# A change to a kernel

A Trainium2 kernel in raw Bass. Each change is traced through the code before it is run; then its result is given, and at the end why.

## The inputs

From the reference program:

~~~python
kernel_name = 'mk_adaln_ffn_d2_seqx_r8_7a10b1'
~~~

The reference program's inputs, by name, type and shape:

~~~text
x: float32 [128, 32, 128]
cond_8: float32 [128, 8]
L0_cond_W_base: float32 [128, 128]
L0_cond_b_base: float32 [128]
L0_cond_As: float32 [8, 16, 128]
L0_cond_Bs: float32 [8, 128, 16]
L0_ffn_weight: float32 [128, 128]
L0_ffn_gamma: float32 [128]
L0_ffn_beta: float32 [128]
L1_cond_skill_gate: float32 [8, 128, 512]
L1_cond_skill_up: float32 [8, 128, 512]
L1_cond_skill_down: float32 [8, 512, 128]
L1_cond_shared_gate: float32 [128, 512]
L1_cond_shared_up: float32 [128, 512]
L1_cond_shared_down: float32 [512, 128]
L1_ffn_w_gate: float32 [384, 128]
L1_ffn_w_up: float32 [384, 128]
L1_ffn_w_down: float32 [128, 384]
~~~

## The kernel

This version passes the check below. Parts that the changes do not touch are left out, as marked.

~~~python
from contextlib import ExitStack
import concourse.bass as bass
from concourse import mybir
F32 = mybir.dt.float32
F32R = mybir.dt.float32r
BF16 = mybir.dt.bfloat16
I32 = mybir.dt.int32
I16 = mybir.dt.int16
U16 = mybir.dt.uint16
U32 = mybir.dt.uint32
ALU = mybir.AluOpType
ACT = mybir.ActivationFunctionType
X = mybir.AxisListType.X
XY = mybir.AxisListType.XY
ADD, SUB, MUL = ALU.add, ALU.subtract, ALU.mult
T = 32
E = 8
SL = 8
NT = 39
NM = 36
NSLOT = SL * NT
XR = 4
DW = 136
RM = 12582912.0
J0 = 2
class Waits:
    def __init__(self, e):
        self.e, self.passed = e, {}
    def wait_ge(self, sem, n):
        if n > self.passed.get(sem.name, 0):
            self.e.wait_ge(sem, n)
            self.passed[sem.name] = n
def program(nc, x, cond, Wb, bb, As, Bs, fw, gamma, beta, sg, su, sd, hg, hu, hd, wg, wu, wd, out):
    ctx = ExitStack()
    with ctx:
        base = 16512
        off = [base]
        def at(name, shape, dt, o=None):
            n = 2 if dt in (BF16, I16, U16) else 4
            for d in shape[1:]:
                n *= d
            n = (n + 31) // 32 * 32
            if o is None:
                o = off[0]
                off[0] += n
            assert o + n <= 229344, (name, o + n)
            return nc.alloc_sbuf_tensor_at(name, shape, dt, offset=o)
        def sem(name):
            return ctx.enter_context(nc.semaphore(name))
        ps = ctx.enter_context(nc.psum_tensor("ps", [128, 4096], F32))
        bank = [ps[:, 512 * i:512 * i + 512] for i in range(8)]
        X1 = at("X1", [128, T, 128], F32)
        WT = at("WT", [128, 2, 2, 512], F32R, base)
        identF = at("identF", [128, 128], F32)
        WQ = at("WQ", [128, 9, 128], F32)
        S = at("S", [128, 192], F32)
# ... lines 57 to 61 left out
        WD = at("WD", [128, 2, E * 512], F32R)
        Wr = at("Wr", [128, 3, 2, 2, 512], F32R)
        RX = off[0]
        XT = at("XT", [128, 2, T, 128], F32R)
        C = at("C", [128, T * DW], F32)
        RH = off[0]
# ... lines 68 to 71 left out
        RQ = off[0]
# ... lines 73 to 75 left out
        RS = off[0]
        SHh = [at(f"SHh{m}", [128, 512], F32R) for m in range(2)]
        SHl = [at(f"SHl{m}", [128, 512], F32R) for m in range(2)]
        SD = at("SD", [128, 2, 512], F32R)
# ... lines 80 to 86 left out
        xTh = at("xTh", [128, 3, 512], F32R)
        xTl = at("xTl", [128, 3, 512], F32R)
        hs = at("hs", [128, 2, 512], F32)
# ... lines 90 to 112 left out
        ST = at("ST", [128, 2, 8], F32)
        KC = at("KC", [128, 8], F32)
        assert off[0] <= RH
        off[0] = RH
        wst = at("wst", [128, 4, 2, 512], F32R)
        WbTh = at("WbTh", [128, 128], F32R)
        WbTl = at("WbTl", [128, 128], F32R)
        AsTh = at("AsTh", [128, 128], F32R)
        AsTl = at("AsTl", [128, 128], F32R)
        BT = at("BT", [128, 128], F32)
# ... lines 123 to 126 left out
        xnT = at("xnT", [128, T * 128], F32, RQ)
# ... lines 128 to 131 left out
        U = at("U", [128, 3, 4096], F32, R1 + 49152)
        G = at("G", [128, 3, 4096], F32, RH)
        tS = at("tS", [128, 4, 1024], F32, R1)
        U_i = at("U_i", [128, 3, 4096], I16, R1)
        UA = at("UA", [128, 12, 1024], I16, R1 + 16384)
# ... lines 137 to 140 left out
        xscr = nc.dram_tensor("xscr", (128, T * 128), F32, kind="Internal").ap()
        wscr = nc.dram_tensor("wscr", (E * 128, 2048), F32, kind="Internal").ap()
        s_cond, s_as, s_wb, s_bs = sem("s_cond"), sem("s_as"), sem("s_wb"), sem("s_bs")
        s_x = [sem(f"s_x{i}") for i in range(5)]
        s_rows, s_fw, s_wq = sem("s_rows"), sem("s_fw"), sem("s_wq")
        s_stg = [sem(f"s_stg{i}") for i in range(8)]
        s_wst = [sem(f"s_wst{i}") for i in range(4)]
        s_wr = [sem(f"s_wr{i}") for i in range(3)]
        s_wz = [sem(f"s_wz{i}") for i in range(NT - NM)]
        s_xs = [sem(f"s_xs{i}") for i in range(2)]
        s_xr, s_ob = sem("s_xr"), sem("s_ob")
        k_const, d_const = sem("k_const"), sem("d_const")
        p_xt, p_wt, p_rows, p_hid, p_z, p_var, p_rst, p_route, p_w2 = (
            sem(n) for n in ("p_xt", "p_wt", "p_rows", "p_hid", "p_z", "p_var", "p_rst", "p_route", "p_w2"))
        a_exp, a_xh, a_wt, a_rows, a_sq, a_zg, a_beta, a_whi = (
            sem(n) for n in ("a_exp", "a_xh", "a_wt", "a_rows", "a_sq", "a_zg", "a_beta", "a_whi"))
        d_xl, d_wt, d_rows, d_hid, d_var, d_xn, d_mx1 = (
            sem(n) for n in ("d_xl", "d_wt", "d_rows", "d_hid", "d_var", "d_xn", "d_mx1"))
        d_rt, d_w2, d_hot, d_absw, d_place, d_parts, d_tern, d_ord, d_et = (
            sem(n) for n in ("d_rt", "d_w2", "d_hot", "d_absw", "d_place", "d_parts", "d_tern", "d_ord", "d_et"))
        k_tab, d_tab, p_tab = sem("k_tab"), sem("d_tab"), sem("p_tab")
        k_wlo, k_rst = sem("k_wlo"), sem("k_rst")
# ... lines 163 to 181 left out
        QSC, XSC, XIV, XPQ = 1, 2, 3, 4
        GSC, GIV, GIX, GPQ, GPR, USC, UIV, UIX = range(5, 13)
        YSC, YIV, YIX, OUS, OUR, OSC, ORC, OIX = range(13, 21)
        RMC, ONE = S4[:, 36:37], S4[0:1, 40:41]
        A0, A1, AZ, AV, AR = (bank[0], bank[1]), bank[2], bank[3], bank[4], (bank[5], bank[7])
        BG, BU, BY, BX = (bank[0], bank[1]), (bank[2], bank[3]), (bank[4], bank[5]), (bank[6], bank[7])
        NG, NR, HK = 2 * E, 2 * E + 3, 4 * J0
        IOTA, PART, TRI0, IDENT, TRI, CTR, HALVES, MEAN, PLACES = 3, 4, 5, 6, 7, 8, 9, 10, 11
        SPLITS = (0, 2, 2, 3, 3, 2, 2, 2, 0, 3, 0, 0)
        LARGEST = {10: 0, 12: 1, 14: 2, 18: 3, 22: 4, 26: 5, 30: 6, 33: 7}
        WDS = {8: (0,), 10: (1, 2), 11: (3, 4)}
        WTURN = (20, 22, 24)
        WHY = "made from the slots' rows alone"
        def on_pool(m):
            return m < 4 or (HK <= m <= 29 and m % 2 == 0)
        def low_at(m):
            return (k_shl if on_pool(m) else d_shl), sum(on_pool(x) == on_pool(m) for x in range(m + 1))
        def cols(j):
            return slice(512 * j, 512 * j + 512)
        def both(A, b=0):
            return A[:, 2 * b:2 * b + 2, :].rearrange("p u n -> p (u n)")
        def wide_c(A):
            return A.rearrange("p (t b) -> p t b", t=4)
        def group(j):
            return C[:, 4 * DW * j:4 * DW * (j + 1)].rearrange("p (t b) -> p t b", t=4)[:, :, 0:128]
        def spot(r):
            return C[:, bass.ds(r, T, step=DW)]
        def place(n):
            return (n if n < HK else n + 2) % 4
        def half(q, h):
            return slice(256 * (q % 2) + 128 * h, 256 * (q % 2) + 128 * h + 128)
        def pair(i):
            return i % 2 if i < NM else 1
        def x_half(a, j):
            return XT[:, a, 4 * j:4 * j + 4, :].rearrange("p t b -> p (t b)")
        SX, IX, SU, IU, SG_, IG, SGQ, S2, I2, S3, I3, SXQ, SGR, TMP, MXC, MXG, MXU, MX2, MX3, RC = range(44, 64)
        GM, UM, G2M, OM = 66, 78, 90, 104
        def col(k):
            return S[:, k:k + 1]
        def slot(s):
            return ps[:, 1024 * s:1024 * s + 1024]
        def sloti(s):
            return slot(s).bitcast(I32)
        def pc(p):
            return slice(1024 * p, 1024 * p + 1024)
        HALF = {"": slice(0, 1024), "a": slice(0, 512), "b": slice(512, 1024)}
        ORDER = [(q, jp) for jp in range(4) for q in range(3)]
        PIECE = [4 * q + jp for q, jp in ORDER]
        POOLED = (3, 6, 9)
# ... lines 231 to 233 left out
        PE_ORDER = "u0 u1 gt u2 gsp u3 u4 u5 u6 u7 u8 u9 u10 u11 ut usp".split()
        ACT_ORDER = ("e0 e1 e2 q0 e3 s0 e4 q1 e5 s1 q2 e6 s2 e7 s3 e8 q4 e9 s4 e10 q5 e11 s5 q7 s6 q8 s7 q10 s8 A4 s9 A7 "
                     "s10 q11 A2 s11a A10 s11b A5 A1 A9 A8 A3 A6 A0 Q0 Q1 Q2 Q3 Q4 Q5 Q6 Q7 Q8 Q9 Q10 A11 Q11").split()
        DVE_ORDER = ("gtop gsc r2 r1 r3 r0 y0 m0 r5 r4 y1 r6 m1 y2 r8 r7 r9 y4 r10 r11 um y5 utop m2 usc m4 y7 m3 m5 y8 m7 "
                     "m6 m8 y10 m10 y11b y11a m9 m11a m11b").split()
        POOL_ORDER = "q6 t0 q3 t1 t2 q9 t3 t4 y3 t5 t6 t7 y6 t8 t9 t10 y9 t11a t11b v0 v1 v2 v3 v4 v5 v6 v7 v8 v9 v10 v11".split()
        OF = {0: 2, 1: 3, 2: 2, 4: 3, 5: 2, 7: 1, 8: 3, 10: 2, 11: 0}
        def nth(order, step):
            return sum(k[0] == step[0] and k[1:2].isdigit() for k in order[:order.index(step) + 1])
        def pooled_nth(step):
            return sum(k[0] == step[0] and int(k[1:]) in POOLED for k in POOL_ORDER[:POOL_ORDER.index(step) + 1] if k[1:].isdigit())
        def part(j, a_, b_):
            return ps[:, 1536 * (j % 2):1536 * (j % 2) + 1536].bitcast(I32).rearrange("p (q n) -> p q n", q=3)[:, :, 128 * a_:128 * b_]
        PARTS = [(0, 1, 2, 3, 4), (0, 2, 4)] + 6 * [(0, 4)]
        OPARTS = [sum(len(x) - 1 for x in PARTS[:j + 1]) for j in range(8)]
        def o_part(j, t):
            return (OPARTS[j - 1] if j else 0) + sum(x <= t for x in PARTS[j][:-1])
        def home(j, t):
            return bank[0 if (j, t // 2) == (7, 1) else 6 + j % 2]
        block = ctx.enter_context(nc.Block())
        @block.tensor
        def _(e):
            w = Waits(e)
            def turn(o_, i_):
                return e.transpose(o_, i_, identF[:, :])
            def mm(o_, l, r, start=True, stop=True):
                return e.matmul(o_, l, r, start=start, stop=stop, skip_group_check=True)
            def busy(k, B, w_, x_):
                for _ in range(k):
                    mm(B, w_, x_)
            def turn_max(k, B, src):
                w.wait_ge(d_col, k + 1)
                turn(B[0:1, 0:128], src).then_inc(p_max, 1)
            def spread_max(k, B):
                w.wait_ge(d_top, k + 1)
                mm(B[:, 128:129], ONE.broadcast_to([1, 128]), S4[0:1, 41 + k:42 + k]).then_inc(p_max, 1)
            w.wait_ge(d_w2, 1)
            w.wait_ge(k_const, IDENT)
            turn(bank[6][:, 384:512], w2r[:, :]).then_inc(p_w2, 1)
            def hidden(i):
                b = i % 3
                w.wait_ge(a_xh, i + 1)
                w.wait_ge(d_wt, 1)
                if i >= 1:
                    w.wait_ge(d_hid, i)
                mm(A1, AsTh[:, :], xTh[:, b, :], True, False)
                mm(A1, AsTl[:, :], xTh[:, b, :], False, False)
                w.wait_ge(d_xl, i + 1)
                mm(A1, AsTh[:, :], xTl[:, b, :], False, True).then_inc(p_hid, 1)
            for n in range(12):
                i = n
                if i < 8:
                    w.wait_ge(s_x[0 if i == 0 else (i + 2) // 2], 16)
                    if i >= 2:
                        w.wait_ge(d_xl, i - 1)
                    for t in range(4):
                        last = turn(A0[i % 2][:, 128 * t:128 * t + 128], X1[:, 4 * i + t, :])
                    last.then_inc(p_xt, 1)
                if n == 0:
                    w.wait_ge(s_as, 16)
                    turn(bank[7][:, 128:256], asr[:, :]).then_inc(p_wt, 1)
                if n == 1:
                    w.wait_ge(s_wb, 16)
                    w.wait_ge(k_const, CTR)
                    mm(bank[5][:, 0:128], wbr[:, :], ctr[:, :]).then_inc(p_wt, 1)
                if n == 2:
# ... lines 300 to 302 left out
                    for k in range(3):
                        last = mm(AZ[:, k:k + 1], grow[0:1, k, :], ONE)
                    last.then_inc(p_rows, 1)
                    w.wait_ge(s_bs, 16)
                    mm(AV[:, 0:128], bsr[:, :], ctr[:, :]).then_inc(p_rows, 1)
                    w.wait_ge(d_rows, 2)
                    mm(AZ[:, 8:9], ctr[:, :], S[:, 143:144]).then_inc(p_rows, 1)
                i = n - 2
                if 0 <= i < 8:
                    b = i % 3
                    w.wait_ge(a_wt, 2)
                    w.wait_ge(a_rows, 2)
                    if i >= 1:
                        w.wait_ge(a_zg, i)
                    mm(AZ, WbTh[:, :], xTh[:, b, :], True, False)
                    w.wait_ge(d_wt, 2)
                    mm(AZ, WbTl[:, :], xTh[:, b, :], False, False)
                    mm(AZ, WbTh[:, :], xTl[:, b, :], False, False)
                    w.wait_ge(d_hid, i + 1)
                    mm(AZ, BT[:, :], hs[:, i % 2, :], False, True).then_inc(p_z, 1)
                if n == 1:
                    w.wait_ge(d_hot, 1)
                    w.wait_ge(k_const, TRI)
                    mm(bank[6][:, 0:8], tri[:, :], S[:, 64:72])
                    mm(bank[6][:, 8:16], ones[:, :], S[:, 64:72]).then_inc(p_route, 1)
                if n == 4:
                    w.wait_ge(d_absw, 1)
                    mm(bank[6][:, 16:17], ones[:, :], S[:, 10:11]).then_inc(p_route, 1)
                if n == 6:
                    w.wait_ge(d_place, 2)
                    mm(bank[6][0:1, 0:NSLOT], bcF[:, :], Pm[:, :]).then_inc(p_route, 1)
                if n == 8:
                    w.wait_ge(d_parts, 2)
                    w.wait_ge(d_ord, 1)
                    mm(bank[6][:, 18:20], ones[:, :], S[:, 46:48])
                    turn(bank[6][:, 384:512], tpos[:, :]).then_inc(p_route, 1)
                if n != 2 and 0 <= n - 1 < 8:
                    hidden(n - 1)
                i = n - 2
                if 0 <= i < 8:
                    w.wait_ge(a_sq, i + 1)
# ... lines 344 to 346 left out
                    for t in range(4):
                        last = mm(AV[:, t:t + 1], sq[:, i % 2, 128 * t:128 * t + 128], KC[:, 4:5])
                    last.then_inc(p_var, 1)
                i = n - 3
                if 0 <= i < 8:
                    w.wait_ge(k_rst, i + 1)
                    w.wait_ge(d_rows, 3)
                    if i >= 2:
                        w.wait_ge(d_xn, i - 1)
                    for t in range(4):
                        last = mm(AR[i % 2][:, 128 * t:128 * t + 128], ST[:, i % 2, 4 + t:5 + t].broadcast_to([128, 128]), identF[:, :])
                    last.then_inc(p_rst, 1)
            w.wait_ge(a_zg, 8)
            busy(12, bank[2], WbTh[:, :], xTh[:, 0, :])
            turn_max(0, bank[6], S[:, 180:181])
# ... lines 362 to 364 left out
            def shared_up(n):
                j, q, b = n // 4, n % 4, n % 2
                ws = slice(128 * q, 128 * q + 128)
                w.wait_ge(d_xt, j + 1)
                w.wait_ge(k_wlo, NR)
                if n >= 2:
                    w.wait_ge(a_sg, n - 1)
# ... lines 372 to 374 left out
                mm(BG[b], SHl[0][:, ws], x_half(0, j), False, False)
                mm(BG[b], SHh[0][:, ws], x_half(1, j), False, True).then_inc(p_sg, 1)
                if n >= 2:
                    w.wait_ge(d_sh, n - 1)
# ... lines 379 to 381 left out
            def shared_down(m):
                j, q = m // 4, m % 4
                k = 0 if j < J0 else j % 2
                ws = slice(128 * q, 128 * q + 128)
                w.wait_ge(*low_at(m))
                if q == 0 and j == 1:
                    w.wait_ge(a_sy, 1)
                if q == 0 and j >= 4:
                    w.wait_ge(d_sy, j - 3)
                mm(BY[k], SD[:, 0, ws], Hh[:, m % 4, :], q == 0, False)
                mm(BY[k], SD[:, 1, ws], Hh[:, m % 4, :], False, False)
                mm(BY[k], SD[:, 0, ws], Hl[:, m % 4, :], False, q == 3).then_inc(p_sd, 1)
# ... lines 394 to 436 left out
            def down(i):
                b = pair(i)
                w.wait_ge(a_wt2, i + 1)
                Z = BY[b][:, 0:256]
# ... lines 441 to 503 left out
            def products(m, k, s):
                q, jp = ORDER[k]
                wh, wl = WFh[:, 3 * m + q, :], WFl[:, 3 * m + q, :]
                for h in range(2):
                    j, B = 2 * jp + h, bank[2 * s + h]
                    w.wait_ge(*((k_xch, j) if j else (a_xch, 1)))
                    mm(B, wh, XCh[:, cols(j)], True, False)
                    mm(B, wl, XCh[:, cols(j)], False, False)
                    w.wait_ge(*((k_xcl, j // 2) if j in (3, 5, 7) else (d_xcl, (1, 2, 3, 0, 4, 0, 5)[j])))
                    last = mm(B, wh, XCl[:, cols(j)], False, True)
                return last
# ... lines 515 to 557 left out
        def _(e):
            w = Waits(e)
            def cp(o_, i_):
                return e.tensor_copy(o_, i_)
            def tt(o_, a, b, op):
                return e.tensor_tensor(o_, a, b, op)
            def ts(o_, a, s1, s2, op0, op1=ALU.bypass):
                return e.tensor_scalar(o_, a, s1, s2, op0, op1)
            def stt(o_, a, s, b, op0, op1):
                return e.scalar_tensor_tensor(out=o_, in0=a, scalar=s, in1=b, op0=op0, op1=op1)
            def red(o_, i_, op, absv=False):
                return e.tensor_reduce(o_, i_, X, op, apply_absolute_value=absv)
            def low(o_, a, hi):
                return tt(o_, a, hi.bitcast(F32), SUB)
            def top(k, B):
                w.wait_ge(p_max, 2 * k + 1)
                red(S4[0:1, 41 + k:42 + k], B[0:1, 0:128], ALU.max).then_inc(d_top, 1)
            routed = 0
            def step(ins):
                nonlocal routed
                ins.then_inc(d_rt, 1)
                routed += 1
                return routed
# ... lines 581 to 595 left out
            n_max = step(e.max(S[:, 24:32], S[:, 16:24]))
            def narrow(i):
                b = i % 3
                w.wait_ge(a_xh, i + 1)
                if i >= 3:
                    w.wait_ge(p_z, i - 2)
                low(xTl[:, b, :], A0[i % 2], xTh[:, b, :]).then_inc(d_xl, 1)
            def hidden(i):
                w.wait_ge(p_hid, i + 1)
                w.wait_ge(d_w2, 2)
                if i >= 2:
                    w.wait_ge(p_z, i - 1)
                tt(hs[:, i % 2, :].rearrange("p (t b) -> p t b", t=4), A1.rearrange("p (t b) -> p t b", t=4),
                   w2T[:, :].rearrange("p (a b) -> p a b", a=1).broadcast_to([128, 4, 128]), MUL).then_inc(d_hid, 1)
            for n in range(12):
                if n < 8:
                    narrow(n)
                if n == 0:
                    w.wait_ge(a_wt, 1)
                    low(AsTl[:, :], bank[7][:, 128:256], AsTh[:, :]).then_inc(d_wt, 1)
                    w.wait_ge(d_rt, n_max)
                    n_i = step(e.max_index(sidx[:, :], S[:, 24:32], S[:, 16:24]))
# ... lines 618 to 637 left out
                if n == 2:
                    hidden(1)
                    w.wait_ge(p_rows, 1)
                    cp(S[:, 8:10], AZ[:, 0:2]).then_inc(d_rows, 1)
                    cp(S[:, 143:144], AZ[:, 2:3]).then_inc(d_rows, 1)
                    w.wait_ge(a_rows, 2)
                    w.wait_ge(d_rows, 1)
                    tt(KC[:, 6:7], KC[:, 5:6], S[:, 8:9], MUL).then_inc(d_rows, 1)
                    w.wait_ge(p_route, 1)
                    step(cp(S[:, 72:80], bank[6][:, 0:8]))
                    n_ = step(ts(S[:, 80:88], bank[6][:, 8:16], 1.0 / SL, 0.5 - 0.5 / SL, MUL, ADD))
                    w.wait_ge(s_fw, 16)
                    red(S[:, 10:11], fwr[:, :], ADD, True).then_inc(d_absw, 1)
                    w.wait_ge(d_rt, n_)
                    n_ = step(ts(S[:, 80:88], S[:, 80:88], RM, RM, ADD, SUB))
                    w.wait_ge(d_rt, n_)
                    n_ = step(cp(S[:, 88:96], S[:, 80:88]))
                    for i in (1, 2):
                        w.wait_ge(d_rt, n_)
                        n_ = step(tt(S[:, 88 + i:89 + i], S[:, 87 + i:88 + i], S[:, 88 + i:89 + i], ADD))
                if n == 3:
                    w.wait_ge(d_rt, n_)
                    n_ = step(tt(S[:, 95:96], S[:, 94:95], S[:, 95:96], ADD))
                    w.wait_ge(d_rt, n_)
                    n_off = step(tt(S[:, 96:104], S[:, 88:96], S[:, 80:88], SUB))
                    step(cp(etF[0:1, NT:NT + 1], S[0:1, 95:96]))
                    n_et = step(ts(etF[:, 0:NT], iof[0:1, 0:NT], S[0:1, 88:89], None, ALU.is_ge))
                    hidden(2)
                    w.wait_ge(d_rt, n_off)
                    n_off = step(stt(S[:, 96:104], S[:, 96:104], float(SL), S[:, 72:80], MUL, ADD))
                def tile_of(i):
                    nonlocal n_et
                    w.wait_ge(d_rt, n_et)
                    n_et = step(stt(etF[:, 0:NT], iof[0:1, 0:NT], S[0:1, 88 + i:89 + i], etF[:, 0:NT], ALU.is_ge, ADD))
                if n == 4:
                    tile_of(1)
                    w.wait_ge(d_rt, n_off)
                    n_off = step(tt(S[:, 48:56], S[:, 48:56], S[:, 96:104], MUL))
                    hidden(3)
                if n in (5, 6, 7, 8):
                    if n == 5:
                        w.wait_ge(k_const, PART)
                        cp(bcF[:, :], bcI[:, :]).then_inc(d_place, 1)
                        w.wait_ge(d_rt, n_tmp)
                        stt(Pm[:, :], iof[:, :], S[:, 43:44], tmpP[:, :], ALU.is_equal, ADD).then_inc(d_place, 1)
                        w.wait_ge(p_route, 2)
                        n_ = step(ts(S[:, 44:45], bank[6][:, 16:17], 0.7 / 16384, None, MUL))
                    if n == 6:
                        w.wait_ge(d_rt, n_)
                        n_7 = step(tt(tsc[:, :], tpos[:, :], tneg[:, :], ADD))
                        step(tt(tpos[:, :], tpos[:, :], tneg[:, :], SUB))
                        w.wait_ge(d_rt, n_7)
                        red(S[:, 46:47], tsc[:, :], ADD).then_inc(d_parts, 1)
                    if n == 7:
                        w.wait_ge(p_route, 3)
                        cp(ordI[:, :], bank[6][0:1, 0:NSLOT]).then_inc(d_ord, 1)
                    hidden(n - 1)
                if n == 9:
                    w.wait_ge(p_route, 4)
                    n_ = step(ts(S[:, 140:141], bank[6][:, 18:19], 1.0, None, ALU.max))
                    cp(tern[:, :], bank[6][:, 384:512]).then_inc(d_tern, 1)
                    w.wait_ge(d_rt, n_)
                    n_ = step(e.reciprocal(S[:, 141:142], S[:, 140:141]))
                i = n - 4
                if 0 <= i < 8:
                    w.wait_ge(a_beta, i + 1)
                    red(S[:, 184 + i:185 + i], xnT[:, cols(i)], ALU.max, True).then_inc(d_mx1, 1)
                if n == 4:
                    tile_of(2)
                    w.wait_ge(d_rt, n_off)
# ... lines 708 to 760 left out
            def shared_hidden(n):
                w.wait_ge(p_su, n + 1)
                w.wait_ge(a_sg, n + 1)
                if 4 <= n < HK:
                    w.wait_ge(*low_at(n - 4))
                if n >= HK + 4:
                    w.wait_ge(*low_at(n - 4))
                tt(HbS[:, place(n), :], Gb[:, n % 2, :], BU[n % 2], MUL).then_inc(d_sh, 1)
            def shared_low(m):
                w.wait_ge(a_shh, m + 1)
                low(Hl[:, m % 4, :], HbS[:, place(m), :], Hh[:, m % 4, :]).then_inc(d_shl, 1)
            for j in range(13):
# ... lines 773 to 792 left out
                n = j - 4
                if 0 <= n < HK:
                    if n == 0:
                        for k in range(4):
                            w.wait_ge(s_wst[k], 64)
                    shared_hidden(n)
                if 1 <= n <= HK and not on_pool(n - 1):
                    shared_low(n - 1)
            w.wait_ge(d_et, 1)
            tiles = e.value_load(etI[0:1, 0, NT:NT + 1], min_val=0, max_val=NT * 512)
            def hidden_of(i):
                w.wait_ge(p_eu, i + 1)
                if i:
                    w.wait_ge(d_ehl, i)
                w.wait_ge(a_eg, i + 1)
                tt(both(HbS), both(Gb), ps[:, 1024:2048], MUL).then_inc(d_eh, 1)
            def low_of(i):
                w.wait_ge(a_ehh, i + 1)
                low(both(Hl, pair(i)), both(HbS), both(Hh, pair(i))).then_inc(d_ehl, 1)
# ... lines 812 to 826 left out
            def wide(c):
                return c.rearrange("p (q a) -> p q a", a=1).broadcast_to([128, 36, 32])
# ... lines 829 to 893 left out
            def c_low(j):
                if j not in (3, 5, 7):
                    w.wait_ge(*((k_xch, j) if j else (a_xch, 1)))
                    low(XCl[:, cols(j)], C_i[:, cols(j)], XCh[:, cols(j)]).then_inc(d_xcl, 1)
            def largest(k, D, m, there):
                p = PIECE[k]
                w.wait_ge(there, k + 1)
                return red(S[:, m + p:m + p + 1], D[:, pc(p)], ALU.max, True)
            def scale(sc, iv, mx, k):
                w.wait_ge(d_sc, XPQ)
                ts(col(sc), mx, col(SXQ), 1e-12, MUL, ALU.max).then_inc(d_sc, 1)
                w.wait_ge(d_sc, k)
                e.reciprocal(col(iv), col(sc)).then_inc(d_sc, 1)
                w.wait_ge(d_sc, k + 1)
                tt(col(iv), col(iv), col(SX), MUL).then_inc(d_sc, 1)
# ... lines 909 to 1000 left out
        def _(e):
            w = Waits(e)
            def do(o_, i_, func=ACT.Copy, **kw):
                return e.activation(o_, i_, func, **kw)
# ... lines 1005 to 1013 left out
            def down_high(k):
                w.wait_ge(s_stg[k], 64 if k < 3 else 48)
                do(WD[:, 0, cols(k)], wdr[:, k, :]).then_inc(a_wdh, 1)
            for n in range(12):
                if n < 8:
                    w.wait_ge(p_xt, n + 1)
                    if n >= 3:
                        w.wait_ge(p_z, n - 2)
                    do(xTh[:, n % 3, :], A0[n % 2]).then_inc(a_xh, 1)
                if n == 0:
                    w.wait_ge(p_wt, 1)
                    do(AsTh[:, :], bank[7][:, 128:256]).then_inc(a_wt, 1)
                if n == 1:
                    w.wait_ge(p_wt, 2)
                    do(WbTh[:, :], bank[5][:, 0:128]).then_inc(a_wt, 1)
                i = n - 4
                if 0 <= i < 8:
                    w.wait_ge(d_xn, i + 1)
                    do(xnT[:, cols(i)], xnT[:, cols(i)], ACT.Identity, bias=S[:, 9:10]).then_inc(a_beta, 1)
                if n == 2:
                    w.wait_ge(p_rows, 2)
                    do(BT[:, :], AV[:, 0:128]).then_inc(a_rows, 1)
                    w.wait_ge(p_rows, 3)
                    do(KC[:, 5:6], AZ[:, 8:9]).then_inc(a_rows, 1)
                i = n - 2
                if 0 <= i < 8:
                    w.wait_ge(p_z, i + 1)
                    if i >= 2:
                        w.wait_ge(p_var, i - 1)
                    do(sq[:, i % 2, :], AZ, ACT.Square, bias=KC[:, 5:6]).then_inc(a_sq, 1)
                    w.wait_ge(d_rows, 3)
                    do(xnT[:, cols(i)], AZ, ACT.Identity, scale=S[:, 8:9], bias=KC[:, 6:7]).then_inc(a_zg, 1)
                for _ in range(SPLITS[n]):
                    b = split % 8
                    w.wait_ge(s_stg[b], 16 * (split // 8 + 1))
                    if 4 <= split < NG:
                        w.wait_ge(s_wst[split % 4], 16 * (split // 4))
                    hi = wst[:, split % 4, 0, :] if split < NG else SHh[split - NG][:, :] if split < NR - 1 else SD[:, 0, :]
                    do(hi, stg[:, b, :]).then_inc(a_whi, 1)
                    split += 1
                for k in WDS.get(n, ()):
                    down_high(k)
            do(S[:, 11:12], S[:, 13:14], ACT.Gelu_apprx_tanh)
            def shared_gelu(n):
                w.wait_ge(p_sg, n + 1)
                if n >= 2:
                    w.wait_ge(d_sh, n - 1)
                do(Gb[:, n % 2, :], BG[n % 2], ACT.Gelu_apprx_tanh).then_inc(a_sg, 1)
            def shared_high(m):
                w.wait_ge(d_sh, m + 1)
                if 4 <= m < HK or m >= HK + 4:
                    w.wait_ge(p_sd, m - 3)
                do(Hh[:, m % 4, :], HbS[:, place(m), :]).then_inc(a_shh, 1)
            def shared_sum(m):
                w.wait_ge(p_sd, m + 1)
                w.wait_ge(k_zero, 1)
                do(group(m // 4), wide_c(BY[0])).then_inc(a_sy, 1)
            for j in range(14):
                if j < 8:
                    w.wait_ge(d_sc, QSC)
                    do(xnT[:, cols(j)], xnT[:, cols(j)], ACT.Identity, scale=S[:, 183:184], bias=RMC).then_inc(a_q, 1)
                if 3 <= j < 11:
                    i = j - 3
                    w.wait_ge(p_x1t, i + 1)
                    w.wait_ge(k_wlo, NR)
                    do(x_half(0, i), bank[5 + i % 3]).then_inc(a_xt, 1)
                    if i < 3:
                        down_high(5 + i)
                n = j - 4
                if n == 0:
                    for k in range(4):
                        w.wait_ge(s_wst[k], 64)
                if 0 <= n < HK:
                    shared_gelu(n)
                if 1 <= n <= HK:
# ... lines 1089 to 1093 left out
            def gelu_of(i):
                w.wait_ge(p_eg, i + 1)
                w.wait_ge(*((d_eh, i) if i else (d_sh, HK)))
                do(both(Gb), ps[:, 0:1024], ACT.Gelu_apprx_tanh).then_inc(a_eg, 1)
            def high_of(i):
                w.wait_ge(d_eh, i + 1)
                w.wait_ge(*((p_ed, i - 1) if i >= 2 else (p_sd, 2 * i + 6)))
                do(both(Hh, pair(i)), both(HbS)).then_inc(a_ehh, 1)
            def down_weights(i):
                at_ = nc.values_load_multi_w_load_instructions(
                    etI[0:1, 0, i:i + 1], engines=(mybir.EngineType.Activation,), min_val=0, max_val=7 * 512,
                    skip_runtime_bounds_check_because=WHY)[1][0]
                if i < 2:
                    w.wait_ge(p_x1t, 4 * i + 4)
                    w.wait_ge(s_xs[i], 64)
                    w.wait_ge(a_wdh, E)
                    w.wait_ge(k_wdl, E)
                else:
                    w.wait_ge(p_ed, i - 1)
                do(WT[:, i % 2, :, :], WD[:, :, bass.ds(at_, 512)]).then_inc(a_wt2, 1)
# ... lines 1114 to 1146 left out
            def c_round(j):
                if j % 2 == 0:
                    w.wait_ge(d_sc, XIV)
                    do(wide_c(C_i[:, cols(j)]), group(j), ACT.Identity, scale=col(IX)).then_inc(a_ci, 1)
                if j == 0:
                    w.wait_ge(a_ci, 1)
                    do(XCh[:, cols(j)], C_i[:, cols(j)]).then_inc(a_xch, 1)
# ... lines 1154 to 1198 left out
        def _(e):
            w = Waits(e)
            def ts(o_, a, s1, s2, op0=MUL, op1=ADD):
                return e.tensor_scalar(o_, a, s1, s2, op0, op1)
            def low(o_, a, hi):
                return e.tensor_tensor(o_, a, hi.bitcast(F32), SUB)
# ... lines 1205 to 1214 left out
            w.wait_ge(k_const, IDENT)
            ts(ctr[:, :], identF[:, :], 1.0, -1.0 / 128).then_inc(k_const, 1)
            e.memset(KC[:, 0:4], -0.5).then_inc(k_const, 1)
            e.memset(KC[:, 4:5], 1.0 / 128).then_inc(k_const, 1)
            e.iota(vint[:, :], pattern=[[0, NT + 1], [1, SL]], base=128, channel_multiplier=0).then_inc(k_const, 1)
            split = 0
            for n in range(12):
                i = n - 2
                if 0 <= i < 8:
                    w.wait_ge(d_var, i + 1)
                    w.wait_ge(k_const, HALVES)
                    if i >= 2:
                        w.wait_ge(p_rst, i - 1)
                    e.tensor_tensor(ST[:, i % 2, 4:8], ST[:, i % 2, 0:4], KC[:, 0:4], ALU.pow).then_inc(k_rst, 1)
                for _ in range(SPLITS[n]):
                    hi, lo = ((wst[:, split % 4, 0, :], wst[:, split % 4, 1, :]) if split < NG else
                              (SHh[split - NG][:, :], SHl[split - NG][:, :]) if split < NR - 1 else (SD[:, 0, :], SD[:, 1, :]))
                    w.wait_ge(a_whi, split + 1)
                    low(lo, stg[:, split % 8, :], hi).then_inc(k_wlo, 1)
                    split += 1
            w.wait_ge(k_const, PLACES)
# ... lines 1236 to 1241 left out
            def down_low(k):
                w.wait_ge(a_wdh, k + 1)
                low(WD[:, 1, cols(k)], wdr[:, k, :], WD[:, 0, cols(k)]).then_inc(k_wdl, 1)
            for k in range(5):
                down_low(k)
# ... lines 1247 to 1249 left out
            def shared_low(m):
                w.wait_ge(a_shh, m + 1)
                low(Hl[:, m % 4, :], HbS[:, place(m), :], Hh[:, m % 4, :]).then_inc(k_shl, 1)
# ... lines 1253 to 1286 left out
            def c_low(j):
                if j % 2:
                    w.wait_ge(d_sc, XIV)
                    ts(wide_c(C_i[:, cols(j)]), group(j), col(IX), 0.0).then_inc(k_ci, 1)
                if j:
                    w.wait_ge(*((k_ci, j // 2 + 1) if j % 2 else (a_ci, j // 2 + 1)))
                    ts(XCh[:, cols(j)], C_i[:, cols(j)], 1.0, 0.0).then_inc(k_xch, 1)
                if j in (3, 5, 7):
                    ts(group(j), wide_c(C_i[:, cols(j)]), 1.0, 0.0).then_inc(k_cf, 1)
                    w.wait_ge(k_xch, j)
                    w.wait_ge(k_cf, j // 2)
                    low(wide_c(XCl[:, cols(j)]), group(j), wide_c(XCh[:, cols(j)])).then_inc(k_xcl, 1)
# ... lines 1299 to 1335 left out
        def _(e):
            w = Waits(e)
            for k, (a_, b_) in enumerate(((0, 4), (4, 8), (8, 16), (16, 24), (24, 32))):
                e.dma_start(X1[:, a_:b_, :], x[:, a_:b_, :]).then_inc(s_x[k], 16)
            for k, v in enumerate((gamma, beta, bb)):
                e.dma_start(grow[0:1, k, :], v.rearrange("(a n) -> a n", a=1)).then_inc(s_rows, 16)
            def staged(n):
                if n < NG:
                    e.dma_start(stg[:, n % 8, :], (sg, su)[n % 2][n // 2]).then_inc(s_stg[n % 8], 16)
                elif n < NR - 1:
                    e.dma_start(stg[:, n % 8, :], (hg, hu)[n - NG]).then_inc(s_stg[n % 8], 16)
                else:
                    e.dma_start(stg[:, n % 8, :].rearrange("p (c h) -> p c h", c=4),
                                hd.rearrange("(c p) h -> p c h", p=128)).then_inc(s_stg[n % 8], 16)
# ... lines 1350 to 1353 left out
            for n in range(NR):
                w.wait_ge(k_wlo, n + 1)
                if n < NG:
                    e.dma_start(wscr[128 * (n // 2):128 * (n // 2) + 128, 1024 * (n % 2):1024 * (n % 2) + 1024],
                                wst[:, n % 4, :, :].bitcast(F32).rearrange("p a h -> p (a h)")).then_inc(s_wst[n % 4], 16)
                if n + 8 < NR:
                    staged(n + 8)
                for k in {11: (0,), 12: (1,), 13: (2,), 14: (3,), 15: (4, 5, 6, 7)}.get(n, ()):
# ... lines 1362 to 1367 left out
            def load_tile(i, done):
                w.wait_ge(d_et, 1)
                row = e.value_load(etI[0:1, 1, i:i + 1], min_val=0, max_val=7 * 128)
                for k in range(4):
                    w.wait_ge(s_wst[k], 64)
                if i in (0, 1):
                    w.wait_ge(k_wdl, E)
                if i >= 3:
                    w.wait_ge(p_eu, i - 2)
                e.dma_start(Wr[:, i % 3, :, :, :].bitcast(F32).rearrange("p m a h -> p (m a h)"),
                            wscr[bass.ds(row, 128), :]).then_inc(done, 16)
            load_tile(2, s_wr[2])
            for j in range(8):
                w.wait_ge(d_x1, j + 1)
                e.dma_start(xscr[:, cols(j)], X1w[:, cols(j)]).then_inc(s_xs[j // 4], 16)
                if j == 3:
                    for i in (0, 1):
# ... lines 1385 to 1404 left out
_INS = ['x', 'cond_8', 'L0_cond_W_base', 'L0_cond_b_base', 'L0_cond_As', 'L0_cond_Bs', 'L0_ffn_weight', 'L0_ffn_gamma',
        'L0_ffn_beta', 'L1_cond_skill_gate', 'L1_cond_skill_up', 'L1_cond_skill_down', 'L1_cond_shared_gate',
        'L1_cond_shared_up', 'L1_cond_shared_down', 'L1_ffn_w_gate', 'L1_ffn_w_up', 'L1_ffn_w_down']
def kernel(**inputs):
# ... lines 1409 to 1414 left out
    for name in _INS:
        a = _np.ascontiguousarray(inputs[name])
        arrays[f"in_{name}_dram"] = a
        args.append(nc.dram_tensor(f"in_{name}_dram", a.shape, _mybir.dt.from_np(a.dtype), kind="ExternalInput").ap())
    args.append(nc.dram_tensor("out_0_dram", (128, 32, 128), _mybir.dt.float32, kind="ExternalOutput").ap())
# ... lines 1420 to 1423 left out
~~~

## The check

Each version is built for the chip and then run in the instruction-level simulator with its race detector on. The run must end, and the outputs must be finite and agree with the reference within bounds. A version can fail by a data race, a semaphore race, a deadlock, NaN or inf, wrong values, a read of memory that it has not written, or a refusal by the build. The simulator fills memory that was never written with NaN and refuses most reads of bytes that still belong to an earlier tile. The race detector takes semaphore waits and drains, with what follows from them, as order. Queue order serves between TensorE's matmuls and transposes, except in the row-tile case below; on another engine it does not order a compute instruction's write after an earlier compute instruction's read, whatever the distance. It also counts as data races, when nothing orders them, two engines on one PSUM bank and 32-partition quadrant, reads included; two matmuls from different row tiles of one tiling mode into one bank and quadrant; and two Pool instructions in which different Q7 cores both read or both write the same 16 partitions, the cores being counted from each operand's start partition. A wait on an engine's compute instruction covers its earlier compute instructions. Most reads of SBUF or PSUM bytes last written under another tensor's name are refused, padding included.

## Change 1, to the kernel above

~~~diff
--- before.py
+++ after.py
@@ -23,6 +23,7 @@
 DW = 136
 RM = 12582912.0
 J0 = 2
+WRING = 5
 class Waits:
     def __init__(self, e):
         self.e, self.passed = e, {}
@@ -114,7 +115,7 @@
         KC = at("KC", [128, 8], F32)
         assert off[0] <= RH
         off[0] = RH
-        wst = at("wst", [128, 4, 2, 512], F32R)
+        wst = at("wst", [128, WRING, 2, 512], F32R)
         WbTh = at("WbTh", [128, 128], F32R)
         WbTl = at("WbTl", [128, 128], F32R)
         AsTh = at("AsTh", [128, 128], F32R)
@@ -144,7 +145,7 @@
         s_x = [sem(f"s_x{i}") for i in range(5)]
         s_rows, s_fw, s_wq = sem("s_rows"), sem("s_fw"), sem("s_wq")
         s_stg = [sem(f"s_stg{i}") for i in range(8)]
-        s_wst = [sem(f"s_wst{i}") for i in range(4)]
+        s_wst = [sem(f"s_wst{i}") for i in range(WRING)]
         s_wr = [sem(f"s_wr{i}") for i in range(3)]
         s_wz = [sem(f"s_wz{i}") for i in range(NT - NM)]
         s_xs = [sem(f"s_xs{i}") for i in range(2)]
@@ -187,11 +188,15 @@
         BG, BU, BY, BX = (bank[0], bank[1]), (bank[2], bank[3]), (bank[4], bank[5]), (bank[6], bank[7])
         NG, NR, HK = 2 * E, 2 * E + 3, 4 * J0
         IOTA, PART, TRI0, IDENT, TRI, CTR, HALVES, MEAN, PLACES = 3, 4, 5, 6, 7, 8, 9, 10, 11
-        SPLITS = (0, 2, 2, 3, 3, 2, 2, 2, 0, 3, 0, 0)
+        SPLITS = (0, 2, 2, 2, 2, 2, 2, 2, 2, 3, 0, 0)
         LARGEST = {10: 0, 12: 1, 14: 2, 18: 3, 22: 4, 26: 5, 30: 6, 33: 7}
         WDS = {8: (0,), 10: (1, 2), 11: (3, 4)}
         WTURN = (20, 22, 24)
         WHY = "made from the slots' rows alone"
+        TURNS = {**{n: (n,) for n in range(2)}, 2: (2, 3), **{n: (n + 1,) for n in range(3, 7)}}
+        BASES = {**{n: (n - 2,) for n in range(2, 8)}, 8: (6, 7)}
+        def stored(k):
+            return 16 * len(range(k, NG, WRING))
         def on_pool(m):
             return m < 4 or (HK <= m <= 29 and m % 2 == 0)
         def low_at(m):
@@ -280,15 +285,36 @@
                 mm(A1, AsTl[:, :], xTh[:, b, :], False, False)
                 w.wait_ge(d_xl, i + 1)
                 mm(A1, AsTh[:, :], xTl[:, b, :], False, True).then_inc(p_hid, 1)
+            def turns(i):
+                w.wait_ge(s_x[0 if i == 0 else (i + 2) // 2], 16)
+                if i >= 2:
+                    w.wait_ge(d_xl, i - 1)
+                for t in range(4):
+                    last = turn(A0[i % 2][:, 128 * t:128 * t + 128], X1[:, 4 * i + t, :])
+                last.then_inc(p_xt, 1)
+            def base_of(i):
+                b = i % 3
+                w.wait_ge(a_wt, 2)
+                w.wait_ge(a_rows, 2)
+                if i >= 1:
+                    w.wait_ge(a_zg, i)
+                mm(AZ, WbTh[:, :], xTh[:, b, :], True, False)
+                w.wait_ge(d_wt, 2)
+                mm(AZ, WbTl[:, :], xTh[:, b, :], False, False)
+                mm(AZ, WbTh[:, :], xTl[:, b, :], False, False)
+                w.wait_ge(d_hid, i + 1)
+                mm(AZ, BT[:, :], hs[:, i % 2, :], False, True).then_inc(p_z, 1)
+            def spread_of(i):
+                w.wait_ge(k_rst, i + 1)
+                w.wait_ge(d_rows, 3)
+                if i >= 2:
+                    w.wait_ge(d_xn, i - 1)
+                for t in range(4):
+                    last = mm(AR[i % 2][:, 128 * t:128 * t + 128], ST[:, i % 2, 4 + t:5 + t].broadcast_to([128, 128]), identF[:, :])
+                last.then_inc(p_rst, 1)
             for n in range(12):
-                i = n
-                if i < 8:
-                    w.wait_ge(s_x[0 if i == 0 else (i + 2) // 2], 16)
-                    if i >= 2:
-                        w.wait_ge(d_xl, i - 1)
-                    for t in range(4):
-                        last = turn(A0[i % 2][:, 128 * t:128 * t + 128], X1[:, 4 * i + t, :])
-                    last.then_inc(p_xt, 1)
+                if n in TURNS:
+                    turns(TURNS[n][0])
                 if n == 0:
                     w.wait_ge(s_as, 16)
                     turn(bank[7][:, 128:256], asr[:, :]).then_inc(p_wt, 1)
@@ -305,21 +331,16 @@
                     last.then_inc(p_rows, 1)
                     w.wait_ge(s_bs, 16)
                     mm(AV[:, 0:128], bsr[:, :], ctr[:, :]).then_inc(p_rows, 1)
+                    hidden(2)
                     w.wait_ge(d_rows, 2)
                     mm(AZ[:, 8:9], ctr[:, :], S[:, 143:144]).then_inc(p_rows, 1)
-                i = n - 2
-                if 0 <= i < 8:
-                    b = i % 3
-                    w.wait_ge(a_wt, 2)
-                    w.wait_ge(a_rows, 2)
-                    if i >= 1:
-                        w.wait_ge(a_zg, i)
-                    mm(AZ, WbTh[:, :], xTh[:, b, :], True, False)
-                    w.wait_ge(d_wt, 2)
-                    mm(AZ, WbTl[:, :], xTh[:, b, :], False, False)
-                    mm(AZ, WbTh[:, :], xTl[:, b, :], False, False)
-                    w.wait_ge(d_hid, i + 1)
-                    mm(AZ, BT[:, :], hs[:, i % 2, :], False, True).then_inc(p_z, 1)
+                if n in BASES:
+                    base_of(BASES[n][0])
+                if n == 2:
+                    turns(3)
+                if n == 8:
+                    spread_of(5)
+                    base_of(7)
                 if n == 1:
                     w.wait_ge(d_hot, 1)
                     w.wait_ge(k_const, TRI)
@@ -336,8 +357,10 @@
                     w.wait_ge(d_ord, 1)
                     mm(bank[6][:, 18:20], ones[:, :], S[:, 46:48])
                     turn(bank[6][:, 384:512], tpos[:, :]).then_inc(p_route, 1)
-                if n != 2 and 0 <= n - 1 < 8:
-                    hidden(n - 1)
+                if n == 1:
+                    hidden(0)
+                if 3 <= n < 8:
+                    hidden(n)
                 i = n - 2
                 if 0 <= i < 8:
                     w.wait_ge(a_sq, i + 1)
@@ -347,15 +370,8 @@
                     for t in range(4):
                         last = mm(AV[:, t:t + 1], sq[:, i % 2, 128 * t:128 * t + 128], KC[:, 4:5])
                     last.then_inc(p_var, 1)
-                i = n - 3
-                if 0 <= i < 8:
-                    w.wait_ge(k_rst, i + 1)
-                    w.wait_ge(d_rows, 3)
-                    if i >= 2:
-                        w.wait_ge(d_xn, i - 1)
-                    for t in range(4):
-                        last = mm(AR[i % 2][:, 128 * t:128 * t + 128], ST[:, i % 2, 4 + t:5 + t].broadcast_to([128, 128]), identF[:, :])
-                    last.then_inc(p_rst, 1)
+                if 0 <= n - 3 < 8 and n != 8:
+                    spread_of(n - 3)
             w.wait_ge(a_zg, 8)
             busy(12, bank[2], WbTh[:, :], xTh[:, 0, :])
             turn_max(0, bank[6], S[:, 180:181])
@@ -608,7 +624,7 @@
                 tt(hs[:, i % 2, :].rearrange("p (t b) -> p t b", t=4), A1.rearrange("p (t b) -> p t b", t=4),
                    w2T[:, :].rearrange("p (a b) -> p a b", a=1).broadcast_to([128, 4, 128]), MUL).then_inc(d_hid, 1)
             for n in range(12):
-                if n < 8:
+                if n < 3:
                     narrow(n)
                 if n == 0:
                     w.wait_ge(a_wt, 1)
@@ -655,6 +671,15 @@
                     for i in (1, 2):
                         w.wait_ge(d_rt, n_)
                         n_ = step(tt(S[:, 88 + i:89 + i], S[:, 87 + i:88 + i], S[:, 88 + i:89 + i], ADD))
+                    hidden(2)
+                i = n - 4
+                if 0 <= i < 8:
+                    w.wait_ge(a_beta, i + 1)
+                    red(S[:, 184 + i:185 + i], xnT[:, cols(i)], ALU.max, True).then_inc(d_mx1, 1)
+                if 2 <= n < 7:
+                    narrow(n + 1)
+                if 3 <= n < 8:
+                    hidden(n)
                 if n == 3:
                     w.wait_ge(d_rt, n_)
                     n_ = step(tt(S[:, 95:96], S[:, 94:95], S[:, 95:96], ADD))
@@ -662,7 +687,6 @@
                     n_off = step(tt(S[:, 96:104], S[:, 88:96], S[:, 80:88], SUB))
                     step(cp(etF[0:1, NT:NT + 1], S[0:1, 95:96]))
                     n_et = step(ts(etF[:, 0:NT], iof[0:1, 0:NT], S[0:1, 88:89], None, ALU.is_ge))
-                    hidden(2)
                     w.wait_ge(d_rt, n_off)
                     n_off = step(stt(S[:, 96:104], S[:, 96:104], float(SL), S[:, 72:80], MUL, ADD))
                 def tile_of(i):
@@ -673,15 +697,14 @@
                     tile_of(1)
                     w.wait_ge(d_rt, n_off)
                     n_off = step(tt(S[:, 48:56], S[:, 48:56], S[:, 96:104], MUL))
-                    hidden(3)
                 if n in (5, 6, 7, 8):
                     if n == 5:
                         w.wait_ge(k_const, PART)
                         cp(bcF[:, :], bcI[:, :]).then_inc(d_place, 1)
+                        w.wait_ge(p_route, 2)
+                        n_ = step(ts(S[:, 44:45], bank[6][:, 16:17], 0.7 / 16384, None, MUL))
                         w.wait_ge(d_rt, n_tmp)
                         stt(Pm[:, :], iof[:, :], S[:, 43:44], tmpP[:, :], ALU.is_equal, ADD).then_inc(d_place, 1)
-                        w.wait_ge(p_route, 2)
-                        n_ = step(ts(S[:, 44:45], bank[6][:, 16:17], 0.7 / 16384, None, MUL))
                     if n == 6:
                         w.wait_ge(d_rt, n_)
                         n_7 = step(tt(tsc[:, :], tpos[:, :], tneg[:, :], ADD))
@@ -691,17 +714,12 @@
                     if n == 7:
                         w.wait_ge(p_route, 3)
                         cp(ordI[:, :], bank[6][0:1, 0:NSLOT]).then_inc(d_ord, 1)
-                    hidden(n - 1)
                 if n == 9:
                     w.wait_ge(p_route, 4)
                     n_ = step(ts(S[:, 140:141], bank[6][:, 18:19], 1.0, None, ALU.max))
                     cp(tern[:, :], bank[6][:, 384:512]).then_inc(d_tern, 1)
                     w.wait_ge(d_rt, n_)
                     n_ = step(e.reciprocal(S[:, 141:142], S[:, 140:141]))
-                i = n - 4
-                if 0 <= i < 8:
-                    w.wait_ge(a_beta, i + 1)
-                    red(S[:, 184 + i:185 + i], xnT[:, cols(i)], ALU.max, True).then_inc(d_mx1, 1)
                 if n == 4:
                     tile_of(2)
                     w.wait_ge(d_rt, n_off)
@@ -793,8 +811,8 @@
                 n = j - 4
                 if 0 <= n < HK:
                     if n == 0:
-                        for k in range(4):
-                            w.wait_ge(s_wst[k], 64)
+                        for k in range(WRING):
+                            w.wait_ge(s_wst[k], stored(k))
                     shared_hidden(n)
                 if 1 <= n <= HK and not on_pool(n - 1):
                     shared_low(n - 1)
@@ -1014,12 +1032,14 @@
             def down_high(k):
                 w.wait_ge(s_stg[k], 64 if k < 3 else 48)
                 do(WD[:, 0, cols(k)], wdr[:, k, :]).then_inc(a_wdh, 1)
+            def turned(i):
+                w.wait_ge(p_xt, i + 1)
+                if i >= 3:
+                    w.wait_ge(p_z, i - 2)
+                do(xTh[:, i % 3, :], A0[i % 2]).then_inc(a_xh, 1)
             for n in range(12):
-                if n < 8:
-                    w.wait_ge(p_xt, n + 1)
-                    if n >= 3:
-                        w.wait_ge(p_z, n - 2)
-                    do(xTh[:, n % 3, :], A0[n % 2]).then_inc(a_xh, 1)
+                if n in TURNS and n < 3:
+                    turned(n)
                 if n == 0:
                     w.wait_ge(p_wt, 1)
                     do(AsTh[:, :], bank[7][:, 128:256]).then_inc(a_wt, 1)
@@ -1035,20 +1055,21 @@
                     do(BT[:, :], AV[:, 0:128]).then_inc(a_rows, 1)
                     w.wait_ge(p_rows, 3)
                     do(KC[:, 5:6], AZ[:, 8:9]).then_inc(a_rows, 1)
-                i = n - 2
-                if 0 <= i < 8:
+                for i in BASES.get(n, ()):
                     w.wait_ge(p_z, i + 1)
                     if i >= 2:
                         w.wait_ge(p_var, i - 1)
                     do(sq[:, i % 2, :], AZ, ACT.Square, bias=KC[:, 5:6]).then_inc(a_sq, 1)
+                    if 2 <= n < 7:
+                        turned(n + 1)
                     w.wait_ge(d_rows, 3)
                     do(xnT[:, cols(i)], AZ, ACT.Identity, scale=S[:, 8:9], bias=KC[:, 6:7]).then_inc(a_zg, 1)
                 for _ in range(SPLITS[n]):
                     b = split % 8
                     w.wait_ge(s_stg[b], 16 * (split // 8 + 1))
-                    if 4 <= split < NG:
-                        w.wait_ge(s_wst[split % 4], 16 * (split // 4))
-                    hi = wst[:, split % 4, 0, :] if split < NG else SHh[split - NG][:, :] if split < NR - 1 else SD[:, 0, :]
+                    if WRING <= split < NG:
+                        w.wait_ge(s_wst[split % WRING], 16 * (split // WRING))
+                    hi = wst[:, split % WRING, 0, :] if split < NG else SHh[split - NG][:, :] if split < NR - 1 else SD[:, 0, :]
                     do(hi, stg[:, b, :]).then_inc(a_whi, 1)
                     split += 1
                 for k in WDS.get(n, ()):
@@ -1081,8 +1102,8 @@
                         down_high(5 + i)
                 n = j - 4
                 if n == 0:
-                    for k in range(4):
-                        w.wait_ge(s_wst[k], 64)
+                    for k in range(WRING):
+                        w.wait_ge(s_wst[k], stored(k))
                 if 0 <= n < HK:
                     shared_gelu(n)
                 if 1 <= n <= HK:
@@ -1227,7 +1248,7 @@
                         w.wait_ge(p_rst, i - 1)
                     e.tensor_tensor(ST[:, i % 2, 4:8], ST[:, i % 2, 0:4], KC[:, 0:4], ALU.pow).then_inc(k_rst, 1)
                 for _ in range(SPLITS[n]):
-                    hi, lo = ((wst[:, split % 4, 0, :], wst[:, split % 4, 1, :]) if split < NG else
+                    hi, lo = ((wst[:, split % WRING, 0, :], wst[:, split % WRING, 1, :]) if split < NG else
                               (SHh[split - NG][:, :], SHl[split - NG][:, :]) if split < NR - 1 else (SD[:, 0, :], SD[:, 1, :]))
                     w.wait_ge(a_whi, split + 1)
                     low(lo, stg[:, split % 8, :], hi).then_inc(k_wlo, 1)
@@ -1355,7 +1376,7 @@
                 w.wait_ge(k_wlo, n + 1)
                 if n < NG:
                     e.dma_start(wscr[128 * (n // 2):128 * (n // 2) + 128, 1024 * (n % 2):1024 * (n % 2) + 1024],
-                                wst[:, n % 4, :, :].bitcast(F32).rearrange("p a h -> p (a h)")).then_inc(s_wst[n % 4], 16)
+                                wst[:, n % WRING, :, :].bitcast(F32).rearrange("p a h -> p (a h)")).then_inc(s_wst[n % WRING], 16)
                 if n + 8 < NR:
                     staged(n + 8)
                 for k in {11: (0,), 12: (1,), 13: (2,), 14: (3,), 15: (4, 5, 6, 7)}.get(n, ()):
@@ -1368,8 +1389,8 @@
             def load_tile(i, done):
                 w.wait_ge(d_et, 1)
                 row = e.value_load(etI[0:1, 1, i:i + 1], min_val=0, max_val=7 * 128)
-                for k in range(4):
-                    w.wait_ge(s_wst[k], 64)
+                for k in range(WRING):
+                    w.wait_ge(s_wst[k], stored(k))
                 if i in (0, 1):
                     w.wait_ge(k_wdl, E)
                 if i >= 3:
~~~

### Trace

1. The hunks in order.
- `WRING = 5`; `wst` grows by 4096 bytes per partition; `s_wst` becomes five semaphores.
- `SPLITS` is respread; `TURNS`, `BASES` and `stored` are new.
- TensorE: `turns`, `base_of` and `spread_of` replace inline code. They touch banks 0, 1 (A0), 3 (AZ), 5, 7 (AR). `turns` runs one trip earlier from n=2, `hidden` (bank 2) also, and n=8 does `spread_of(5)` and `base_of(7)`.
- VectorE: `narrow` and `hidden` move one trip earlier, the `d_mx1` reduction moves up, and the `S[:, 44:45]` read of bank 6 goes before `Pm`.
- ScalarE: `turned` goes between the Square and the `a_zg` write; `BASES` drives it.
- Pool and SP index `wst` by `% WRING`; final waits use `stored(k)`.

2. Are all indices covered once? `turns`: n=0→0, 1→1, 2→2 then 3, 3..6→4..7. `turned`: 0, 1, 2, then n=2..6→3..7. `narrow`: the same eight. TensorE `hidden`: 0 at n=1, 2 at n=2, 3..7 after. `hidden(1)` is in left-out lines; the old `n != 2` guard skipped only 1, and `d_hid` 2 needs it, so it sits in the n == 2 block. `base_of`: 0..5 at n=2..7, 6 and 7 at n=8. `spread_of`: 0..4 at n=3..7, 5 at n=8, 6 and 7 at n=9, 10. All eight each, ascending.

3. Ring counts. `SPLITS` sums 2·8+3 = 19 = NR. `stored(0)` counts 0, 5, 10, 15: 64. `stored(1..4)` give 48. Stores on slot `n % WRING` give 4, 3, 3, 3, 3, which agrees. Split 5 waits `s_wst[0]` 16 (store 0), split 10 waits 32, split 15 waits 48 (store 10). A store is issued only after `k_wlo`, after that slot's previous wait, so one DMA per semaphore is in flight. A wait on a leftover hard-coded 64 could hang, but every printed consumer was changed; unprinted ones decide nothing here.

4. Can the splits stall? Splits by trip: n=1: 0,1; n=2: 2,3; n=3: 4,5; n=8: 14,15; n=9: 16..18. Split 7 at n=4 needs store 2, `k_wlo` 3, made by Pool at n=2. Split 14 needs store 9, Pool n=5. `down_high(0)` at n=8 needs SP's n=11, `k_wlo` 12, Pool n=6. `down_high(4)` at n=11 needs `k_wlo` 16, Pool n=8. All are earlier.

5. Does trip 2 deadlock? TensorE: `hidden(2)` waits `a_xh` 3, `d_hid` 2, `d_xl` 3. ScalarE makes the first at the start of its n=2, VectorE makes `d_xl` 3 at its start and `d_hid` 2 in `hidden(1)`, before its wait on `a_rows` 2. Then `d_rows` 2 follows `p_rows` 1, already issued. `p_rows` 3 lets ScalarE give `a_rows` 2. `base_of(0)` gives `p_z` 1, `turns(3)` waits `d_xl` 2 and gives `p_xt` 4. ScalarE's Square waits `p_z` 1, `turned(3)` waits `p_xt` 4: both issued. VectorE `hidden(2)` waits `p_hid` 3 and `p_z` 1; `narrow(3)` waits `a_xh` 4. No cycle.

6. Middle trip, n=5. TensorE: `turns(6)` needs `d_xl` 5 (VectorE n=3). `base_of(3)` needs `a_zg` 3 (ScalarE n=4) and `d_hid` 4 (VectorE n=3). `hidden(5)` needs `a_xh` 6, `d_hid` 5, `d_xl` 6, all made in trip 4. VectorE first runs the reduction 1, needing `a_beta` 2, hence `d_xn` 2. The old code put this reduction before the left-out tail too, so that `d_xn` must come by the end of trip 4. `narrow(6)` needs `a_xh` 7 from ScalarE n=5, after `p_z` 4 and `p_var` 2. `hidden(5)` needs `p_hid` 6. The tail's `p_var` and `p_rst` come later on TensorE. Everything advances.

7. Trip 8. `base_of(6)` needs `a_zg` 6 and `d_hid` 7. `spread_of(5)` needs `k_rst` 6, which Pool makes at n=7 from `d_var` 6, and `d_xn` 4. `base_of(7)` needs `a_zg` 7: ScalarE's i=6 pass needs `p_z` 7 and `p_var` 5. Its i=7 pass needs `p_z` 8 and `p_var` 6, made at TensorE n=7. Then variance 6 waits `a_sq` 7. At n=9 variance 7 waits `a_sq` 8. No wait looks forward.

8. Are the earlier writes safe? `xTh[0]` by `turned(3)` follows `p_z` 1; TensorE's `base_of(0)` and `hidden(0)` have read it, and `hidden(0)` waited on `d_xl` 1, which covers VectorE's reader. `xTl[0]` by `narrow(3)` likewise. `hs[0]` by VectorE `hidden(2)` waits `p_z` 1. A0[1] by `turns(3)` waits `d_xl` 2, and `narrow(1)` itself waited `a_xh` 2, so both readers have left bank 1.

9. Bank collisions; the Trainium skill's PSUM page says two engines on one bank and quadrant collide even at different columns. Bank 2: `hidden(i)` waits `d_hid` i. Bank 3: `AZ[:, 8:9]` waits `d_rows` 2, `base_of(0)` waits `a_rows` 2, and `base_of(7)` waits `a_zg` 7, after both ScalarE reads. Banks 5 and 7: `spread_of(5)` waits `d_xn` 4, covering use 3. `sq[1]` for i=7 waits `p_var` 6, covering variance 5. Bank 4's waits in the variance block are partly left out, but that block is unchanged.

10. Bank 6: the read of column 16 now precedes `Pm`. TensorE's n == 6 write waits `d_place` 2, which is `Pm`, so the wait now covers the read as well. `p_route` 2 comes from TensorE n=4 on `d_absw` 1, made at VectorE n=2. The S44 step still comes before trip 6 waits for `n_`.

11. Do moved addresses matter? `WbTh` through `BT` move 4096 bytes up inside the area from RH. The sizes under RH and the following lines are left out, so no total against RQ can be formed. A late reader is `busy(12, bank[2], WbTh...)`. The shared-phase buffers are written by ScalarE and VectorE only after all `s_wst` counts and after `p_sg` or `p_su`, which come later on TensorE than `busy`. Pool's `shared_low` follows through `a_shh`. Closed for the printed code.

12. Operands: no instruction has a new form; `wst` slot 4 is written by ScalarE and Pool under that name before the DMA reads it at `k_wlo` n+1. `busy` writes bank 2 after `a_zg` 8, hence after `base_of(7)` waited `d_hid` 8.

13. No fault is met in the printed lines. The riskiest new access is `turned(3)` overwriting `xTh[0]` within trip 2, closed by `w.wait_ge(p_z, i - 2)`. The residual risk is unseen layout and unseen uses of `s_wst`. The forecast is that the version passes.

Verdict before the run: it passes the check (chance of passing: 84 in 100).

### Result

The version passed the check. It also gave the right result on a Trainium2 chip.

## Why change 1 passed

A near version failed with a data race:

~~~text
PsumBankConflict: PSUM bank conflict (core 0): PE WRITE(ps) and the earlier DVE READ(ps) both use PSUM bank 6, partitions 0-31, and nothing orders them: the earlier instruction is DVE instruction #75 and engine PE is only synchronized with DVE instructions through #74.
Prior Instruction I-3144 : DVE TensorScalarPtr wait:S[p_route]>=2 out=[dt.float32@S_53_set+44:[[192, 128], [1, 1]]] in=[dt.float32@ps_set+3088:[[4096, 128], [1, 1]], 0.000042724609375] op0=AluOpType.mult reverse0=False op1=AluOpType.bypass reverse1=False apply_transpose=False is_tensor_scalar_addr=False is_scalar_tensor_tensor=False is_tensor_tensor_scan=False negate_second_output=False  update:S[d_rt]++1
[cut]
~~~

From that version to this one:

~~~diff
--- before.py
+++ after.py
@@ -702,8 +702,8 @@
                         w.wait_ge(k_const, PART)
                         cp(bcF[:, :], bcI[:, :]).then_inc(d_place, 1)
+                        w.wait_ge(p_route, 2)
+                        n_ = step(ts(S[:, 44:45], bank[6][:, 16:17], 0.7 / 16384, None, MUL))
                         w.wait_ge(d_rt, n_tmp)
                         stt(Pm[:, :], iof[:, :], S[:, 43:44], tmpP[:, :], ALU.is_equal, ADD).then_inc(d_place, 1)
-                        w.wait_ge(p_route, 2)
-                        n_ = step(ts(S[:, 44:45], bank[6][:, 16:17], 0.7 / 16384, None, MUL))
                     if n == 6:
                         w.wait_ge(d_rt, n_)
~~~

The tightest place is bank 6. VectorE reads column 16 in `ts(S[:, 44:45], bank[6][:, 16:17], ...)` at n == 5, and TensorE writes `bank[6][0:1, 0:NSLOT]` at n == 6 behind `w.wait_ge(d_place, 2)`. The Trainium skill's PSUM page makes two engines on one bank and quadrant a collision, even at different columns.

In the kernel before the change the read stood after `Pm`, so `d_place` did not cover it. What did was `hidden(n - 1)` after that read in VectorE's n == 5: the base matmul with i = 4 at TensorE n == 6 waited `d_hid` 5, raised after that read. The change runs `hidden(n)` early in the trip, so `d_hid` 5 now comes from VectorE n == 4 and `d_xl` 6, awaited by `turns(7)`, from the same trip. Neither covers the read.

Moving the read ahead of `Pm` puts it under `d_place` 2, since a wait on an engine's compute instruction covers its earlier compute instructions. The near version kept the old order: its message names DVE #75, the read with `wait:S[p_route]>=2`, and says PE is synchronized only through #74, the place of `Pm` in that order. The message cuts off the PE instruction; likely it is the n == 6 matmul, the next printed bank 6 write.

The trace in hindsight. The forecast was right. Step 10 decided it: the read now precedes `Pm`, so `d_place` 2 covers it. That is the needed line, but the step treats the cover as a bonus ("covers the read as well") and does not trace that the early `hidden(n)` took away the old cover through `d_hid` 5. Step 13 names `turned(3)` as the riskiest access instead of this one. Step 2 inferred `hidden(1)` from left-out lines, step 6 placed `d_xn` in a left-out tail, and step 11 could not form the layout total. The pass settles for this version the layout doubt and the doubt over unseen uses of `s_wst`.

To carry over. When work is moved earlier on one engine, list which of its semaphores had been covering reads only because those reads stood before the increment. For a PSUM bank shared by two engines, check that a wait before the other engine's write still covers the last read.
